# Perceiver block with cross-attention, feature-map causal attention and a gated MLP

A Trainium2 kernel in raw Bass, and a series of changes to it. Each change is traced through the code, then its result is given.

For each of four batches the kernel attends from 256 queries over 4,096 context rows in eight chunks of sixteen steps, then runs a tail of feature-map causal attention, two residual layer norms and a gated MLP. The tensor engine alternates scores in `ps_s` with value products in `ps_o`, projects the next chunk's keys and values through `ps_p`, and slips stages of the former batch's tail in through `ps_a`. The scalar engine takes exponentials, the vector engine evacuates and normalises, Pool raises powers and builds `kfeat`, and the sync queue moves chunks and stacks keys by way of DRAM scratch. Counted semaphores order all of it: `Signals.at` turns a stage name into a count of `operand`, `product`, `acted` or `kfeat`. The last batch's tail runs `alone`, rotating over the four `ps_s` banks, and a verdict on the softmax denominators then decides whether a general path recomputes the result.

## The inputs

The reference program's inputs, by name, type and shape:

~~~text
x: float32 [4, 256, 256]
ctx_1024: float32 [4, 4096, 256]
L0_xattn_Wq: float32 [256, 256]
L0_xattn_bq: float32 [256]
L0_xattn_Wk: float32 [256, 256]
L0_xattn_bk: float32 [256]
L0_xattn_Wv: float32 [256, 256]
L0_xattn_bv: float32 [256]
L0_xattn_Wh: float32 [256, 256]
L0_xattn_bh: float32 [256]
L0_attn_Wqkv: float32 [256, 768]
L0_attn_bqkv: float32 [768]
L0_attn_Wout: float32 [256, 256]
L0_attn_bout: float32 [256]
L0_attn_omega: float32 [2, 16, 16, 32]
L0_attn_quad_nodes: float32 [2]
L0_attn_quad_weights: float32 [2]
L0_ffn_w_gate: int32 [768, 256]
L0_ffn_w_up: int32 [768, 256]
L0_ffn_w_down: int32 [256, 768]
~~~

## The kernel

This version passes the check below. Parts that the changes do not touch are left out, as marked.

~~~python
import concourse.bass as bass
from concourse import mybir
from contextlib import ExitStack
FP32 = mybir.dt.float32
FP32R = mybir.dt.float32r
BF16 = mybir.dt.bfloat16
INT32 = mybir.dt.int32
ALU = mybir.AluOpType
ACT = mybir.ActivationFunctionType
AX = mybir.AxisListType
B, S, D = 4, 256, 256
T = 4096
H = 16
DH = D // H
P = 128
CI = D // P
ST = S // P
CH = 512
NCH = T // CH
TT = CH // P
GH = 4
G = H // GH
STEPS = TT * G
M, R = 32, 2
F = R * M
HID = 768
HB = HID // P
EPS = 1e-5
QUANT = 1.0 / 127.0
KEY_PART = (0, 0, 0, 1, 1, 2)
QUERY_PART = (0, 1, 2, 0, 1, 0)
SLOTS = len(KEY_PART)
STACK = SLOTS * DH
LAG = 2
NPROB = 4
BANKS_ALONE = 4
SAMPLE = 64
DEN_LEAST, DEN_MOST = 2.0 ** -40, 2.0 ** 40
UNITS = {0: ("k", 0, 0), 1: ("k", 0, 1), 4: ("k", 1, 0), 5: ("k", 1, 1),
         8: ("v", 0, 0), 10: ("v", 1, 0), 12: ("v", 2, 0), 13: ("v", 3, 0)}
PROLOGUE = ["ln0", ("k", 0, 0), ("k", 0, 1), "ln0T", ("k", 1, 0), ("k", 1, 1), "q", "kbd",
            "max0", ("v", 0, 0), "max1", ("v", 1, 0), "max2", ("v", 2, 0), "max3", ("v", 3, 0), "maxT"]
SPLIT, SPLIT_LAST = 7, 13
VECTOR_ONLY = (*(f"gate{k}" for k in range(HB)), "ln0", "kbd", "qcopy", "qcopy0", "fullmax", "o", "ss0", "ss1", "norm0", "norm1")
HEAD = ["ln0", "ln0T", "q", "kbd", "max0", "max1", "max2", "max3", "maxT", "qcopy"]
HEAD_GENERAL = ["ln0", "ln0T", "q", "qcopy0", "fullmax", "maxT", "qcopy"]
TAIL_STEPS = [("o", 0), ("oT0", 3), ("oT1", 1), ("yT", 10), ("wh", 1), ("ln1T", 4), ("qk0", 1), ("ss0", 0),
              ("qk1", 1), ("ss1", 0), ("v", 1), ("norm0", 3), ("norm1", 4), ("qkT0", 1), ("qkT1", 3), ("feat0", 1), ("feat1", 1)]
for _g in range(G):
    TAIL_STEPS += [(f"feat{2 * _g + 1}", 1)] if _g else []
    TAIL_STEPS += [(f"A{4 * _g}", 2 if _g < 2 else 1), (f"A{4 * _g + 1}", 1)]
    TAIL_STEPS += [(f"feat{2 * _g + 2}", 1)] if _g < G - 1 else []
    TAIL_STEPS += [(f"A{4 * _g + 2}", 1), (f"A{4 * _g + 3}", 1), (f"pv{_g}", 1)]
TAIL_STEPS += [("o2T0", 1), ("o2T1", 1), ("y2T", 1), ("wout", 1), ("ln2T", 4)]
for _k in range(HB):
    TAIL_STEPS += [(f"gu{_k}", 2), (f"gate{_k}", 1)]
TAIL_STEPS += [("down", 4)]
TAIL = [name for name, _ in TAIL_STEPS]
KEYS_STEPS = (2, 6, 7)
def spread(stages):
    at, step = {}, 0
    for name, behind in stages:
        step += behind
        while step % STEPS in KEYS_STEPS and behind:
            step += 1
        at[name] = step
    return at
AT = spread(TAIL_STEPS)
NORMALISED = TAIL.index("oT1") + 1
FEATS = [f"feat{p}" for p in range(H // 2)]
GATES = [f"gu{k}" for k in range(HB)]
HEAD_AT = {"ln0": 110, "ln0T": 113, "q": 115, "kbd": 119, "max0": 120, "max1": 121, "max2": 122, "max3": 123,
           "maxT": 124}
HEAD_AT_FIRST = {**HEAD_AT, "ln0": 112, "ln0T": 114, "q": 116}
ACT_BEHIND = {**{n: 2 for n in FEATS}, **{n: 1 for n in GATES}}
NEEDS = {"maxT": "max3", "oT0": "o", "oT1": "o", "qk1": "ln1T", "v": "ln1T", "qkT0": "norm0", "qkT1": "norm1",
         **{n: "qkT1" for n in FEATS}, **{f"A{h}": "qkT1" for h in range(H)},
         **{f"pv{g}": f"A{GH * g + GH - 1}" for g in range(G)}, "o2T0": "pv3", "o2T1": "pv3",
         **{f"gu{k}": f"gate{k - 2}" if k >= 2 else "ln2T" for k in range(HB)},
         **{f"max{n}": "kbd" for n in range(4)}}
class Signals(dict):
    NAMES = ("ctx_in", "ctx_split",
# ... lines 83 to 86 left out
             "mscores", "mreduced",
             "x_in", "q_written", "q_stacked", "q_ready", "o_written", "o_in", "stored",
             "product", "operand",
             "variance", "powered",
             "acted", "kfeat",
             "landed")
    def __init__(self, sem, prefix, head):
        for name in self.NAMES:
            self[name] = sem(prefix + name)
        self["k_stacked"] = [sem(prefix + "k_stacked0"), sem(prefix + "k_stacked1")]
        self.stages = {
            "product": ([n for n in head if n not in VECTOR_ONLY], [n for n in TAIL if n not in VECTOR_ONLY]),
            "operand": (head, TAIL),
            "powered": (["ln0"], ["wh", "norm0", "norm1", "wout"]),
            "acted": ([], FEATS + GATES), "kfeat": ([], FEATS),
            "x_in": (["x"], ["x"]),
        }
    def at(self, kind, clock, name):
        heads, tails, is_tail = clock
        per_head, per_tail = self.stages[kind]
        total = (per_tail if is_tail else per_head).index(name) + 1
        if per_head:
            total = heads * len(per_head) + total
        if per_tail:
            total = tails * len(per_tail) + total
        return total
    def ready(self, clock, name, banks):
        stages, products = self.stages["operand"][clock[2]], self.stages["product"][clock[2]]
        i, k = stages.index(name), products.index(name)
        need = NEEDS.get(name)
        i = stages.index(need) if need in stages else i - 1
        if k >= banks:
            i = max(i, stages.index(products[k - banks]))
        return self.at("operand", clock, stages[i])
def perceiver(nc, x, ctxT, wqT, bq, wkT, bk, wvT, bv, whT, bh, wqkv, bqkv, wout, bout,
              omega, nodes, weights, wgT, wuT, wdT, out):
    ctx = ExitStack()
    with ctx:
        def sb(name, shape, dt=FP32):
            return ctx.enter_context(nc.sbuf_tensor(name, shape, dt))
        def sem(name):
            return ctx.enter_context(nc.semaphore(name))
        def scratch(name, shape, dt):
            return nc.dram_tensor(name, shape, dt, kind="Internal").ap()
# ... lines 131 to 177 left out
        v1 = sb("v1", [P, ST, H, 32])
        ss, rnorm = sb("ss", [P, ST, 2 * H]), sb("rnorm", [P, ST, 2 * H])
        qkT = sb("qkT", [P, 4, S])
        feat = sb("feat", [P, 2, 2, S])
# ... lines 182 to 185 left out
        wu_int = [t[:, :, :, :].rearrange("p a b c -> p (a b c)")[:, 0:HID].bitcast(INT32) for t in (feat, kfeat)]
        hid = flat_amat.rearrange("p (k s) -> p k s", s=S)
        x_parts = [sb("x_hi", [P, CI, S], FP32R)[:, :, :], sb("x_lo", [P, CI, S], FP32R)[:, :, :]]
        gate_e, up = kfeat[:, 0, :, :], kfeat[:, 1, :, :]
        wstage = feat[:, :, :, :].rearrange("p a b c -> p (a b c)")
        ps_s = [ctx.enter_context(nc.psum_tensor(f"ps_s{i}", [P, 1024], FP32)) for i in range(2)]
        ps_o = ctx.enter_context(nc.psum_tensor("ps_o", [P, 1024], FP32))
        ps_p = ctx.enter_context(nc.psum_tensor("ps_p", [P, 512], FP32))
        ps_a = ctx.enter_context(nc.psum_tensor("ps_a", [P, 512], FP32))
# ... lines 195 to 197 left out
        hot_rows = sem("hot_rows")
        judged = sem("judged")
        fast = Signals(sem, "f_", HEAD)
        general = Signals(sem, "g_", HEAD_GENERAL)
        block = ctx.enter_context(nc.Block())
        BS = NCH * STEPS
        def looped_passes(eng, body, p0=0):
            body(p0, 0, p0 // 2, True, False)
            with eng.Fori(0, NCH // 2 - 1) as c:
                body(c * 2 + (p0 + 1), 1, c + p0 // 2, False, False)
                body(c * 2 + (p0 + 2), 0, c + (p0 // 2 + 1), False, False)
            body(p0 + NCH - 1, 1, p0 // 2 + NCH // 2 - 1, False, True)
        def unrolled_passes(body):
            for p in range(NCH):
                body(p, p % 2, p // 2, p == 0, p == NCH - 1)
        def stages_at(step, table, behind=None):
            return [n for n in table if table[n] + (behind or {}).get(n, 0) == step]
        def bank_of(c, name, clock, alone):
            if not alone or name == "down":
                return ps_a
            k = c.stages["product"][clock[2]].index(name) % BANKS_ALONE
            return ps_s[k // 2][:, k % 2 * 512:(k % 2 + 1) * 512]
        def head_of(b):
            return (b, b - 1, False)
        def tail_of(b):
            return (b + 2, b, True)
        def head_general(b):
            return (b, b, False)
        def tail_general(b):
            return (b + 1, b, True)
        def wr(a):
            return a.rearrange("(i p) n -> p i n", p=P)
        @block.sync
        def _(sp):
            def reg(value):
                return value if isinstance(value, int) else sp.to_reg(value)
            def address(value):
                return value if isinstance(value, int) else sp.snap(value)
            def wait_all(*pairs):
                pairs = [(s, reg(v)) for s, v in pairs]
                for s, v in pairs:
                    sp.wait_ge(s, v)
            def load_ctx(c, ppb, q):
                b, t0 = address((q // ppb) % B), address((q % NCH) * CH)
                if not (isinstance(q, int) and q == 0):
                    wait_all((c["ctx_split"], q))
                src = ctxT.rearrange("b (i p) t -> p b i t", p=P)
                sp.dma_start(ctx_raw[:, :, :],
                             src[:, bass.ds(b, 1), :, bass.ds(t0, CH)].rearrange("p b i t -> p (b i) t")
                             ).then_inc(c["ctx_in"], 16)
            def write_keys(c, q):
                for j in range(CI):
                    wait_all((c["k_parts"], q * 2 + (j + 1)))
                    sp.dma_start(kscr[:, j * P:(j + 1) * P, :].rearrange("i p t -> p i t"),
                                 kparts[:, :, j, :]).then_inc(c["k_written"], 16)
            def stack_keys(c, q, par, used=None):
                wait_all((c["k_written"], q * 32 + 32), *([used] if used else []))
                for n in range(SLOTS):
                    sp.dma_start(kstack[par][n * DH:(n + 1) * DH, :, :],
                                 kscr[KEY_PART[n]].rearrange("(h d) t -> d h t", d=DH)
                                 ).then_inc(c["k_stacked"][par], 16)
            def load_x(c, b, *waits):
                b = address(b)
                wait_all(*waits)
                sp.dma_start(xs[:, :, :],
                             x[bass.ds(b, 1), :, :].rearrange("b (i p) d -> p (b i) d", p=P)).then_inc(c["x_in"], 16)
            def stack_queries(c, clock, heads):
                written = reg(heads * 48 + 48)
                wait_all((c["operand"], c.at("operand", clock, "q")))
                for i in range(3):
                    sp.dma_start(qscr[i].rearrange("(j p) s -> p j s", p=P), qparts[:, i, :, :]
                                 ).then_inc(c["q_written"], 16)
                sp.wait_ge(c["q_written"], written)
                for n in range(SLOTS):
                    sp.dma_start(qnext[n * DH:(n + 1) * DH, :, :],
                                 qscr[QUERY_PART[n]].rearrange("(h d) s -> d h s", d=DH)).then_inc(c["q_stacked"], 16)
            def write_output(c, clock):
                wait_all((c["operand"], c.at("operand", clock, "oT1")))
                for t in range(ST):
                    sp.dma_start(oscr[:, t * P:(t + 1) * P, :].rearrange("h s d -> s h d"),
                                 y[:, t, :].rearrange("p (h d) -> p h d", h=H)).then_inc(c["o_written"], 16)
            def regroup_output(c, tails):
                wait_all((c["o_written"], tails * 32 + 32))
                sp.dma_start(y[:, :, :], oscr.rearrange("(t a) (u s) d -> (a u) t (s d)", t=ST, u=S // DH)
                             ).then_inc(c["o_in"], 16)
            def store(c, clock, b):
                b = address(b)
                wait_all((c["operand"], c.at("operand", clock, "down")))
                sp.dma_start(out[bass.ds(b, 1), :, :].rearrange("b (i p) d -> p (b i) d", p=P),
                             y[:, :, :]).then_inc(c["stored"], 16)
# ... lines 288 to 371 left out
        def _(pe):
# ... lines 373 to 389 left out
            def project_free(c, unit, q, vt):
                kind, j, part = unit
                if kind == "k" and part == 0:
                    pe.wait_ge(c["k_out"], q * 2 + (j + 1))
                    if j == 0:
                        pe.wait_ge(c["ctx_split"], q + 1)
                        pe.wait_ge(c["v_ready"], vt + 1)
                elif kind == "v":
                    pe.wait_ge(c["v_ready"], vt + (j + 1))
                    if j == 0:
                        pe.wait_ge(c["k_out"], q * 2 + 3)
            def transpose_blocks(bank, src):
                for i in range(CI):
                    for s in range(ST):
                        last = nc.tensor.transpose(bank[:, i * S + s * P:i * S + (s + 1) * P],
                                                   src[:, s, i * P:(i + 1) * P], ident[:, :])
                return last
            def rows(bank, w, n, col=0):
                for t in range(ST):
                    for k in range(CI):
                        last = mm(bank[:, t * n:(t + 1) * n], xT[:, k, t * P:(t + 1) * P], w[:, k, col:col + n],
                                  start=k == 0, stop=k == CI - 1)
                return last
            def stage(c, name, clock, alone):
                pe.wait_ge(c["operand"], c.ready(clock, name, BANKS_ALONE if alone else 1))
                bank = bank_of(c, name, clock, alone)
                kind, n = name.rstrip("0123456789"), name[len(name.rstrip("0123456789")):]
# ... lines 417 to 439 left out
                elif name == "y2T":
                    last = transpose_blocks(bank, y)
                elif name == "wh":
                    last = rows(bank, wh_sb, D)
                elif name == "wout":
                    last = rows(bank, wout_sb, D)
                elif kind == "qk":
                    for k in range(CI):
                        last = mm(bank[:, :], xT[:, k, n * P:(n + 1) * P], wqkv_sb[:, k, 0:2 * D],
                                  start=k == 0, stop=k == CI - 1)
                elif name == "v":
# ... lines 451 to 455 left out
                elif kind == "feat":
                    for i in range(2):
                        last = mm(bank[:, i * S:(i + 1) * S], om_sb[:, n, :], qkT[:, 2 * i + n // 4, :],
                                  start=True, stop=True)
                elif kind == "A":
                    p = n // 2
                    pe.wait_ge(c["kfeat"], c.at("kfeat", clock, f"feat{p}"))
                    mm(bank[:, 0:S], kfeat[:, p % 2, n % 2, 0:P], feat[:, p % 2, 0, :], start=True, stop=True)
                    last = mm(bank[:, S:S + P], kfeat[:, p % 2, n % 2, P:S], feat[:, p % 2, 0, P:S],
                              start=True, stop=True)
                elif kind == "pv":
                    for j in range(GH):
                        mm(bank[32 * j:32 * j + 32, 0:S], v1[:, 0, n * GH + j, :], amat[:, j, 0:S],
                           start=True, stop=False, skip_group_check=True)
                        last = mm(bank[32 * j:32 * j + 32, P:S], v1[:, 1, n * GH + j, :], amat[:, j, S:S + P],
                                  start=False, stop=True, skip_group_check=True)
                elif kind == "gu":
                    for i, w in enumerate((wg_r, wu_r)):
                        for k in range(CI):
                            for part in range(2):
                                last = mm(bank[:, i * S:(i + 1) * S], w[:, k, n * P:(n + 1) * P],
                                          x_parts[part][:, k, :], start=k + part == 0, stop=k + part == CI)
                elif name == "down":
                    for k in range(HB - 1 if alone else 0, HB):
                        last = down_part(c, k, bank)
                last.then_inc(c["product"], 1)
            def down_part(c, k, bank, clock=None):
                if clock is not None:
                    pe.wait_ge(c["operand"], c.at("operand", clock, f"gate{k}"))
                for t in range(ST):
                    last = mm(bank[:, t * D:(t + 1) * D], hid[:, k, t * P:(t + 1) * P], wd_sb[:, k, :],
                              start=k + t == 0, stop=k == HB - 1, skip_group_check=True)
                return last
            def products(c, names, clock, alone=False):
                for name in names:
                    if alone and name[:4] == "gate" and name != "gate0":
                        down_part(c, int(name[4:]) - 1, ps_a, clock)
                    if name not in VECTOR_ONLY:
                        stage(c, name, clock, alone)
            def value_product(c, n, s, par, starts, stops, vtile):
                i, g = s // G, s % G
                pe.wait_ge(c["exp_done"], n + 3)
                if g == 0:
                    pe.wait_ge(c["v_ready"], vtile + 2)
                for j in range(GH):
                    last = mm(ps_o[32 * j:32 * j + 32, g * S:(g + 1) * S],
                              values[par][:, i, g * GH + j, :], probs[s % NPROB][:, j * S:(j + 1) * S],
                              start=bool(starts and i == 0 and g % 2 == 0),
                              stop=bool(stops and i == TT - 1), skip_group_check=True)
                last.then_inc(c["pv_done"], 1)
            def attend_pass(c, batch, q, n0, vt, stacked, par, first, last_chunk, next_values, at_step, out_free=None):
                pe.wait_ge(c["k_stacked"][par], stacked * 96 + 96)
                for s in range(STEPS):
                    i, g = s // G, s % G
                    pe.wait_ge(c["exp_done"], n0 + (s + 1))
                    if first and s < G:
                        pe.wait_ge(c["q_ready"], batch * G + (s + 1))
                    for j in range(GH):
                        last = mm(ps_s[s % 2][:, j * S:(j + 1) * S],
                                  kstack[par][:, g * GH + j, i * P:(i + 1) * P],
                                  qstack[:, g * GH + j, :], start=True, stop=True)
                    last.then_inc(c["scores"], 1)
                    if s >= LAG:
                        if s == LAG and first and out_free is not None:
                            pe.wait_ge(c["operand"], out_free)
                        value_product(c, n0 + (s - LAG), s - LAG, par, first, last_chunk, vt + (s - LAG) // G)
                    elif not first:
                        value_product(c, n0 + (s - LAG), STEPS + s - LAG, 1 - par, False, False, vt + (-1))
                    if s in UNITS and (UNITS[s][0] == "k" or next_values):
                        project_free(c, UNITS[s], q + 1, vt + TT)
                        project(c, UNITS[s], q + 1, 1 - par)
# ... lines 527 to 542 left out
                def body(p, par, half, first, last_chunk):
                    def at_step(s):
                        if not isinstance(p, int):
                            return
                        step = p * STEPS + s
                        if tail:
                            products(fast, stages_at(step, AT), tail_of(b - 1))
                        products(fast, stages_at(step, HEAD_AT if tail else HEAD_AT_FIRST), (b + 1, b, False))
                    attend_pass(fast, b, b * NCH + p, b * BS + p * STEPS, b * (NCH * TT) + p * TT,
                                b * (NCH // 2) + half, par, first, last_chunk, True, at_step,
                                fast.at("operand", tail_of(b - 1), "o") if tail else None)
# ... lines 554 to 560 left out
            pe.wait_ge(judged, 1)
            nc.tensor.transpose(ps_a[0:1, 0:P], den_ok[:, 0:1], ident[:, :]).then_inc(judged, 1)
            products(fast, TAIL[NORMALISED:], tail_of(B - 1), True)
            pe.wait_ge(judged, 3)
            with pe.If(pe.value_load(verdict_int[0:1, 0:1]) < 1):
# ... lines 566 to 572 left out
                with pe.Fori(0, B) as b:
                    products(c, ["ln0T", "q"], head_general(b))
                    def maximum_pass(p, par, half, first, last_chunk):
                        pe.wait_ge(c["k_stacked"][par], (b * NCH + half) * 96 + 96)
                        if first:
                            pe.wait_ge(c["operand"], c.at("operand", head_general(b), "qcopy0"))
                        q, n0 = b * (2 * NCH) + p, b * BS + p * STEPS
                        for s in range(STEPS):
# ... lines 581 to 593 left out
                    def general_attend(p, par, half, first, last_chunk):
                        attend_pass(c, b, b * (2 * NCH) + p, b * BS + (p - NCH) * STEPS,
                                    b * (NCH * TT) + (p - NCH) * TT, b * NCH + half, par, first, last_chunk,
                                    not last_chunk, lambda s: None)
# ... lines 598 to 600 left out
        def _(pool):
# ... lines 602 to 629 left out
            def power(c, name, clock):
                pool.wait_ge(c["variance"], c.at("powered", clock, name))
                if name[:4] == "norm":
                    n = int(name[4:])
                    pool.tensor_tensor(rnorm[:, n, :], ss[:, n, :], half_power[:, n, :], ALU.pow
                                       ).then_inc(c["powered"], 1)
                else:
                    pool.tensor_tensor(rstd[:, :], veps[:, :], half_power[:, :, 0], ALU.pow
                                       ).then_inc(c["powered"], 1)
# ... lines 639 to 653 left out
            for k in range(CI):
                pool.dma_start(wu_int[k], wuT[k * P:(k + 1) * P, :]).then_inc(i_in, 16)
            pool.dma_start(wd_sb[:, :, :].bitcast(INT32), wr(wdT)).then_inc(i_in, 16)
            def tail(c, clock):
                power(c, "wh", clock)
                power(c, "norm0", clock)
                power(c, "norm1", clock)
                for p in range(H // 2):
                    pool.wait_ge(c["acted"], c.at("acted", clock, f"feat{p}"))
                    for k in range(2):
                        last = pool.tensor_tensor(kfeat[:, p % 2, k, :], feat[:, p % 2, 1, :],
                                                  half_mask[:, k:k + 1].to_broadcast([P, S]), ALU.mult)
                    last.then_inc(c["kfeat"], 1)
                power(c, "wout", clock)
# ... lines 668 to 681 left out
        def _(act):
            def probabilities(c, n, s):
                act.wait_ge(c["scores"], n + 1)
                act.wait_ge(c["pv_done"], n + 1)
                nc.scalar.activation(probs[s % NPROB][:, :], ps_s[s % 2][:, :], ACT.Exp,
                                     scale=float(DH) ** -0.5).then_inc(c["exp_done"], 1)
            def stage(c, name, clock, alone=False):
                if name in FEATS:
                    p = FEATS.index(name)
                    act.wait_ge(c["operand"], c.at("operand", clock, name))
                    nc.scalar.activation(feat[:, p % 2, :, :], feat[:, p % 2, :, :], ACT.Exp, bias=node_neg[:, :]
                                         ).then_inc(c["acted"], 1)
                else:
                    k = GATES.index(name)
                    act.wait_ge(c["product"], c.at("product", clock, name))
                    bank = bank_of(c, name, clock, alone)
                    nc.scalar.activation(gate_e[:, k % 2, :], bank[:, 0:S], ACT.Exp, scale=-QUANT)
                    nc.scalar.activation(up[:, k % 2, :], bank[:, S:2 * S], ACT.Copy).then_inc(c["acted"], 1)
            def loop_of_steps(c, b):
                with act.Fori(0, 2) as half:
                    for s in range(BS // 2):
                        probabilities(c, b * BS + half * (BS // 2) + s, s % STEPS)
            act.wait_ge(setup_pool, 4)
            for i in range(2):
                nc.scalar.activation(kstack[i][STACK:P, :, :], one_hot[STACK:P, :].unsqueeze(2)
                                     .to_broadcast([P - STACK, H, CH]), ACT.Copy).then_inc(hot_rows, 1)
            act.sem_inc(fast["exp_done"], 2)
            loop_of_steps(fast, 0)
# ... lines 710 to 726 left out
        def _(dve):
            v = nc.vector
            def cut(hi, lo, src):
                v.tensor_copy(hi, src)
                dve.drain()
                return v.tensor_tensor(lo, src, hi.bitcast(FP32), ALU.subtract)
            def split_ctx(c, q, par):
                dve.wait_ge(c["ctx_in"], q * 16 + 16)
                cut(ctx_hi[par][:, :, :], ctx_lo[par][:, :, :], ctx_raw[:, :, :]).then_inc(c["ctx_split"], 1)
            def keys_out(c, q, j):
                dve.wait_ge(c["k_proj"], q * 2 + (j + 1))
                if j == 0 and not (isinstance(q, int) and q == 0):
                    dve.wait_ge(c["k_written"], q * 32)
                bias = bk_sb[:, j:j + 1]
                v.tensor_scalar(kparts[:, 0, j, :], ps_p[:, :], bias, None, ALU.add)
                dve.drain()
                v.scalar_tensor_tensor(krest[:, :], ps_p[:, :], bias, kparts[:, 0, j, :], ALU.add, ALU.subtract
                                       ).then_inc(c["k_out"], 1)
                dve.drain()
# ... lines 746 to 749 left out
            def values_out(c, vt, tile, par, steps_before):
                dve.wait_ge(c["v_proj"], vt + (tile + 1))
                if tile == 0 and steps_before is not None:
                    dve.wait_ge(c["pv_done"], steps_before + NPROB)
                v.tensor_tensor(values[par][:, tile, :, 0:DH],
                                ps_p[:, 0:D].rearrange("p (h d) -> p h d", h=H),
                                bv_sb[:, :].rearrange("p (h d) -> p h d", h=H), ALU.add).then_inc(c["v_ready"], 1)
            def layernorm(c, name, clock):
                for t in range(ST):
                    v.bn_stats(stats[:, t, :], xs[:, t, :])
                dve.drain()
                for t in range(ST):
                    v.bn_aggr(mv[:, t, :], stats[:, t, :])
                dve.drain()
                v.tensor_scalar(veps[:, :], mv[:, :, 1], EPS, None, ALU.add).then_inc(c["variance"], 1)
                dve.wait_ge(c["powered"], c.at("powered", clock, name))
                for t in range(ST):
                    last = v.tensor_scalar(xn[:, t, :], xs[:, t, :], mv[:, t, 0:1], rstd[:, t:t + 1],
                                           ALU.subtract, ALU.mult)
                return last
            def normalise(bank, t, floor):
                heads = bank[:, :].rearrange("p (h c) -> p h c", c=32)
                if floor is None:
                    v.tensor_scalar(den_in[:, 0, :], heads[:, :, DH], DEN_LEAST, DEN_MOST, ALU.max, ALU.min)
                    v.reciprocal(rden[:, :], heads[:, :, DH])
                    dve.drain()
                    v.tensor_tensor(den_in[:, 1, :], den_in[:, 0, :], heads[:, :, DH], ALU.is_equal)
                    dve.drain()
                    v.tensor_reduce(den_ok[:, 1:2], den_in[:, 1, :], AX.X, ALU.min)
                    dve.drain()
                    v.tensor_tensor(den_ok[:, 0:1], den_ok[:, 0:1], den_ok[:, 1:2], ALU.min)
                else:
                    v.tensor_scalar(rden[:, :], heads[:, :, DH], floor, None, ALU.max)
                    dve.drain()
                    v.reciprocal(rden[:, :], rden[:, :])
                    dve.drain()
                return v.tensor_tensor(y[:, t, :].rearrange("p (h d) -> p h d", d=DH), heads[:, :, 0:DH],
                                       rden[:, :].unsqueeze(2).to_broadcast([P, H, DH]), ALU.mult)
            def stage(c, name, clock, alone=False, used=None):
                heads, tails, is_tail = clock
                kind, n = name.rstrip("0123456789"), name[len(name.rstrip("0123456789")):]
                n = int(n) if n else 0
                if alone or name in VECTOR_ONLY:
                    dve.drain()
                if name in ("wh", "wout"):
                    if name == "wh":
                        dve.wait_ge(c["x_in"], c.at("x_in", clock, "x") * 16)
                    v.tensor_tensor(xs[:, :, :], xs[:, :, :], (bh_sb if name == "wh" else bout_sb)[:, :].unsqueeze(1)
                                    .to_broadcast([P, ST, D]), ALU.add)
                    dve.drain()
                if name not in VECTOR_ONLY:
                    bank = bank_of(c, name, clock, alone)
                    dve.wait_ge(c["product"], c.at("product", clock, name))
                if name == "ln0":
                    dve.wait_ge(c["x_in"], c.at("x_in", clock, "x") * 16)
                    last = layernorm(c, name, clock)
                elif name == "ln2T":
                    last = cut(x_parts[0], x_parts[1], bank[:, :].rearrange("p (i s) -> p i s", i=CI))
                elif name in ("ln0T", "ln1T", "yT", "y2T"):
                    last = v.tensor_copy(xT[:, :, :], bank[:, :].rearrange("p (i s) -> p i s", i=CI))
                elif name == "q":
                    dve.wait_ge(c["stored"], tails * 16 + 16)
                    for j in range(CI):
                        src, bias = bank[:, j * S:(j + 1) * S], bq_sb[:, j:j + 1]
                        v.tensor_scalar(qparts[:, 0, j, :], src, bias, None, ALU.add)
                        dve.drain()
                        v.scalar_tensor_tensor(y[:, j, :], src, bias, qparts[:, 0, j, :], ALU.add, ALU.subtract)
                    dve.drain()
                    v.tensor_copy(qparts[:, 1, :, :], y[:, :, :])
                    dve.drain()
                    last = v.tensor_tensor(qparts[:, 2, :, :], y[:, :, :], qparts[:, 1, :, :], ALU.subtract)
                elif name == "kbd":
                    for j in range(CI):
                        last = v.tensor_tensor(ksample[:, j, :, :],
                                               kparts[:, 0, j, 0:SAMPLE].unsqueeze(1).to_broadcast([P, H // 2, SAMPLE]),
                                               head_mask[:, :].unsqueeze(2).to_broadcast([P, H // 2, SAMPLE]), ALU.mult)
                elif kind == "max":
                    j, t = n // ST, n % ST
                    last = v.tensor_reduce(neg_max[:, t, 0, j * (H // 2):(j + 1) * (H // 2)],
                                           bank[:, :].rearrange("p (h k) -> p h k", k=SAMPLE), AX.X, ALU.max,
# ... lines 830 to 837 left out
                elif name == "maxT":
# ... lines 839 to 841 left out
                    v.scalar_tensor_tensor(shift_parts[STACK:P, :], shift_hi[STACK:P, :], low_part[STACK:P, :], src,
                                           ALU.mult, ALU.add)
                    dve.drain()
                    last = v.tensor_copy(qnext[STACK:P, :, :],
                                         shift_parts[STACK:P, :].unsqueeze(1).to_broadcast([P - STACK, H, S]))
                elif name in ("qcopy", "qcopy0"):
                    dve.wait_ge(c["q_stacked"], heads * (16 * SLOTS) + 16 * SLOTS)
                    for g in range(G):
                        if used is not None:
                            dve.wait_ge(c["scores"], used - G + g + 1)
                        last = v.tensor_copy(qstack[:, g * GH:(g + 1) * GH, :], qnext[:, g * GH:(g + 1) * GH, :])
                        if name == "qcopy":
                            last.then_inc(c["q_ready"], 1)
                    if name == "qcopy":
                        dve.sem_inc(c["operand"], 1)
                        return
                elif name == "o":
                    dve.wait_ge(c["pv_done"], tails * BS + (BS + NPROB))
                    last = v.tensor_copy(o_sb[:, :, :], ps_o[:, :].rearrange("p (g s) -> p g s", g=G))
                elif kind == "oT":
                    last = normalise(bank, n, None)
                elif kind == "o2T":
                    last = normalise(bank, n, 1e-6)
                elif name in ("wh", "wout"):
                    v.tensor_tensor(xs[:, :, :], xs[:, :, :], bank[:, :].rearrange("p (t d) -> p t d", t=ST), ALU.add)
                    dve.drain()
                    last = layernorm(c, name, clock)
                elif kind == "qk":
                    last = v.tensor_tensor(qk[:, n, :], bank[:, :], bqkv_sb[:, 0:2 * D], ALU.add)
                elif name == "v":
                    for t in range(ST):
                        last = v.tensor_tensor(v1[:, t, :, 0:DH], bank[:, t * D:(t + 1) * D].rearrange("p (h d) -> p h d", h=H),
                                               bqkv_sb[:, 2 * D:3 * D].rearrange("p (h d) -> p h d", h=H), ALU.add)
                elif kind == "ss":
                    sq = feat[:, n, :, :].rearrange("p b s -> p (b s)")
                    v.tensor_tensor(sq, qk[:, n, :], qk[:, n, :], ALU.mult)
                    dve.drain()
                    v.tensor_reduce(ss[:, n, :], sq.rearrange("p (h d) -> p h d", d=DH), AX.X, ALU.add)
                    dve.drain()
                    v.tensor_scalar(ss[:, n, :], ss[:, n, :], 1e-24, None, ALU.max).then_inc(c["variance"], 1)
                    dve.sem_inc(c["operand"], 1)
                    return
                elif kind == "norm":
                    dve.wait_ge(c["powered"], c.at("powered", clock, name))
                    qk3 = qk[:, n, :].rearrange("p (h d) -> p h d", d=DH)
                    last = v.tensor_tensor(qk3, qk3, rnorm[:, n, :].unsqueeze(2).to_broadcast([P, 2 * H, DH]), ALU.mult)
                elif kind == "qkT":
                    last = v.tensor_copy(qkT[:, :, n * P:(n + 1) * P], bank[:, :].rearrange("p (i s) -> p i s", i=4))
                elif kind == "feat":
                    v.tensor_scalar(feat[:, n % 2, :, :].rearrange("p a s -> p (a s)"), bank[:, :],
                                    clip_most[:, :], clip_least[:, :], ALU.min, ALU.max).then_inc(c["operand"], 1)
                    return
                elif kind == "A":
                    last = v.tensor_tensor(amat[:, n % GH, :], bank[:, 0:3 * P], causal[:, :], ALU.mult)
                elif kind == "pv":
                    last = v.tensor_copy(o_sb[:, n, :], bank[:, 0:S])
                elif kind == "gu":
                    dve.wait_ge(c["acted"], c.at("acted", clock, name))
                    last = v.tensor_tensor(hid[:, n, :], up[:, n % 2, :], bank[:, 0:S], ALU.mult)
                elif kind == "gate":
                    e = gate_e[:, n % 2, :]
                    v.tensor_scalar(e, e, 1.0, None, ALU.add)
                    dve.drain()
                    v.reciprocal(e, e)
                    dve.drain()
                    last = v.tensor_tensor(hid[:, n, :], hid[:, n, :], e, ALU.mult)
                elif name == "down":
                    last = v.scalar_tensor_tensor(y[:, :, :], bank[:, :].rearrange("p (t d) -> p t d", t=ST),
                                                  QUANT ** 3, xs[:, :, :], ALU.mult, ALU.add)
                last.then_inc(c["operand"], 1)
            for i in range(2):
                v.memset(values[i][:, :, :, DH:32], 0.0)
# ... lines 914 to 1031 left out
                    def general_attend(p, par, half, first, last_chunk):
                        q = b * (2 * NCH) + p
                        for j in range(CI):
                            keys_out(c, q + 1, j)
                        if not last_chunk:
                            for tile in range(TT):
                                values_out(c, b * (NCH * TT) + (p - NCH + 1) * TT, tile, 1 - par,
                                           b * BS + (p - NCH) * STEPS)
                        split_ctx(c, q + 2, par)
# ... lines 1041 to 1043 left out
def kernel(**inputs):
# ... lines 1045 to 1060 left out
    aps = [nc.dram_tensor(k, a.shape, mybir.dt.from_np(a.dtype), kind="ExternalInput").ap()
           for k, a in arrays.items()]
    out = nc.dram_tensor("out", (B, S, D), FP32, kind="ExternalOutput").ap()
# ... lines 1064 to 1067 left out
~~~

## The check

Each version is built for the chip and then run in the instruction-level simulator with its race detector on. The run must end, and the outputs must be finite and agree with the reference within bounds. A version can fail by a data race (a PSUM bank conflict among them), a semaphore race, a deadlock, NaN or inf, wrong values, a read of memory that it has not written, or a refusal by the build. The simulator fills memory that was never written with NaN and refuses most reads of bytes that still belong to an earlier tile.

## Change 1, to the kernel above

~~~diff
--- before.py
+++ after.py
@@ -44,8 +44,8 @@
 VECTOR_ONLY = (*(f"gate{k}" for k in range(HB)), "ln0", "kbd", "qcopy", "qcopy0", "fullmax", "o", "ss0", "ss1", "norm0", "norm1")
 HEAD = ["ln0", "ln0T", "q", "kbd", "max0", "max1", "max2", "max3", "maxT", "qcopy"]
 HEAD_GENERAL = ["ln0", "ln0T", "q", "qcopy0", "fullmax", "maxT", "qcopy"]
-TAIL_STEPS = [("o", 0), ("oT0", 3), ("oT1", 1), ("yT", 10), ("wh", 1), ("ln1T", 4), ("qk0", 1), ("ss0", 0),
-              ("qk1", 1), ("ss1", 0), ("v", 1), ("norm0", 3), ("norm1", 4), ("qkT0", 1), ("qkT1", 3), ("feat0", 1), ("feat1", 1)]
+TAIL_STEPS = [("o", 0), ("oT0", 1), ("oT1", 1), ("yT", 11), ("wh", 1), ("ln1T", 4), ("qk0", 1), ("ss0", 0),
+              ("qk1", 1), ("ss1", 0), ("v", 1), ("norm0", 3), ("norm1", 4), ("qkT0", 1), ("qkT1", 1), ("feat0", 1), ("feat1", 1)]
 for _g in range(G):
     TAIL_STEPS += [(f"feat{2 * _g + 1}", 1)] if _g else []
     TAIL_STEPS += [(f"A{4 * _g}", 2 if _g < 2 else 1), (f"A{4 * _g + 1}", 1)]
@@ -57,6 +57,8 @@
 TAIL_STEPS += [("down", 4)]
 TAIL = [name for name, _ in TAIL_STEPS]
 KEYS_STEPS = (2, 6, 7)
+WARM = {"yT": 30, "ln1T": 18, "v": 4, "norm0": 18, "norm1": 16, "ln2T": 18, "y2T": 6, "o2T0": 4,
+        **{f"A{h}": 3 for h in range(0, H, 2)}, **{f"gu{k}": 4 for k in range(1, HB)}, "down": 4}
 def spread(stages):
     at, step = {}, 0
     for name, behind in stages:
@@ -486,10 +488,15 @@
                     last = mm(bank[:, t * D:(t + 1) * D], hid[:, k, t * P:(t + 1) * P], wd_sb[:, k, :],
                               start=k + t == 0, stop=k == HB - 1, skip_group_check=True)
                 return last
+            def keep_warm(n):
+                for _ in range(n):
+                    mm(ps_p[:, :], kstack[0][:, 0, 0:P], kstack[0][:, 0, :], start=True, stop=True)
             def products(c, names, clock, alone=False):
                 for name in names:
-                    if alone and name[:4] == "gate" and name != "gate0":
-                        down_part(c, int(name[4:]) - 1, ps_a, clock)
+                    if alone:
+                        keep_warm(WARM.get(name, 0))
+                    if alone and name[:4] == "gate" and name != f"gate{HB - 1}":
+                        down_part(c, int(name[4:]), ps_a, clock)
                     if name not in VECTOR_ONLY:
                         stage(c, name, clock, alone)
             def value_product(c, n, s, par, starts, stops, vtile):
@@ -767,6 +774,12 @@
                     last = v.tensor_scalar(xn[:, t, :], xs[:, t, :], mv[:, t, 0:1], rstd[:, t:t + 1],
                                            ALU.subtract, ALU.mult)
                 return last
+            def residual(bank, bias):
+                v.tensor_tensor(xs[:, :, :], xs[:, :, :], bank[:, :].rearrange("p (t d) -> p t d", t=ST), ALU.add)
+                dve.drain()
+                v.tensor_tensor(xs[:, :, :], xs[:, :, :],
+                                bias[:, :].unsqueeze(1).to_broadcast([P, ST, D]), ALU.add)
+                dve.drain()
             def normalise(bank, t, floor):
                 heads = bank[:, :].rearrange("p (h c) -> p h c", c=32)
                 if floor is None:
@@ -790,12 +803,6 @@
                 kind, n = name.rstrip("0123456789"), name[len(name.rstrip("0123456789")):]
                 n = int(n) if n else 0
                 if alone or name in VECTOR_ONLY:
-                    dve.drain()
-                if name in ("wh", "wout"):
-                    if name == "wh":
-                        dve.wait_ge(c["x_in"], c.at("x_in", clock, "x") * 16)
-                    v.tensor_tensor(xs[:, :, :], xs[:, :, :], (bh_sb if name == "wh" else bout_sb)[:, :].unsqueeze(1)
-                                    .to_broadcast([P, ST, D]), ALU.add)
                     dve.drain()
                 if name not in VECTOR_ONLY:
                     bank = bank_of(c, name, clock, alone)
@@ -863,8 +870,9 @@
                 elif kind == "o2T":
                     last = normalise(bank, n, 1e-6)
                 elif name in ("wh", "wout"):
-                    v.tensor_tensor(xs[:, :, :], xs[:, :, :], bank[:, :].rearrange("p (t d) -> p t d", t=ST), ALU.add)
-                    dve.drain()
+                    if name == "wh":
+                        dve.wait_ge(c["x_in"], c.at("x_in", clock, "x") * 16)
+                    residual(bank, bh_sb if name == "wh" else bout_sb)
                     last = layernorm(c, name, clock)
                 elif kind == "qk":
                     last = v.tensor_tensor(qk[:, n, :], bank[:, :], bqkv_sb[:, 0:2 * D], ALU.add)
~~~

The change retimes several tail stages, adds dummy `keep_warm` matmuls to the `alone` tail, issues each `down_part` at its own gate, and moves the bias addition and `x_in` wait into the `wh`/`wout` branch around `residual`. Two things are to be checked: whether no DMA write of `kstack[0]` is unordered with the `keep_warm` reads, and whether `ps_p` has no pending reader when `keep_warm` overwrites it.

`stack_keys` writes `kstack[par]` with `SLOTS` = 6 DMAs of 16, so one stack adds 96 to `k_stacked[par]`. In the fast path the tensor engine waits for `stacked * 96 + 96`. The last even pass has `b` = 3 and `half` = 3, so `stacked` = 15 and the target is 1,536: the sixteen stacks of even chunks 0 to 30. The last pass, chunk 31, still calls `project(c, UNITS[s], q + 1, 1 - par)`, so keys of chunk 32 are made as well. Chunk 32 is even, and its stack, whose call is among the lines left out, is the seventeenth into `kstack[0]`, up to 1,632.

`keep_warm(30)` for `yT` then reads `kstack[0][:, 0, :]`. The waits printed between the last pass and it name `operand` and `judged`, which do not count those DMAs. The write and the read are unordered, which is a data race. On a chip the torn operand would reach only `ps_p`, as a dummy result.

`ps_p` does not decide: its printed readers are `keys_out` and `values_out`, and `bank_of` gives every product stage of the tail a `ps_s` half or `ps_a`.

Verdict: it fails with a data race.

Result: the version failed with a data race.

~~~text
RaceCondition: Single-core race (core 0)
READ(kstack0) without proper synchronization with prior op WRITE(kstack0) that updates f_k_stacked0 to 1552, but this READ only waited on f_k_stacked0 >= 1536. The prior op is SDMA packets on HWDGE queue of SP (qSPDynamicHW) engines 0,1,2,3,4,5,6,7,8,9,10,11,12,13,14,15 (#354 on engine 0).
Prior Instruction I-557 :  SP DMACopy wait:S[f_exp_done]>=R[SP_tmp_553] out=[dt.bfloat16@kstack0_set:[[8192, 16], [512, 16], [1, 512]]] in=[dt.bfloat16@kscr_set:[[512, 16], [8192, 16], [1, 512]]] queue=qSPDynamicHW mode=Copy oob_is_err=True cce_op=AluOpType.bypass single_packet=False ant_dge_precooked=True  update:S[f_k_stacked0]+=16
[cut]
~~~

## Change 2, to the kernel above

~~~diff
--- before.py
+++ after.py
@@ -44,11 +44,11 @@
 VECTOR_ONLY = (*(f"gate{k}" for k in range(HB)), "ln0", "kbd", "qcopy", "qcopy0", "fullmax", "o", "ss0", "ss1", "norm0", "norm1")
 HEAD = ["ln0", "ln0T", "q", "kbd", "max0", "max1", "max2", "max3", "maxT", "qcopy"]
 HEAD_GENERAL = ["ln0", "ln0T", "q", "qcopy0", "fullmax", "maxT", "qcopy"]
-TAIL_STEPS = [("o", 0), ("oT0", 3), ("oT1", 1), ("yT", 10), ("wh", 1), ("ln1T", 4), ("qk0", 1), ("ss0", 0),
-              ("qk1", 1), ("ss1", 0), ("v", 1), ("norm0", 3), ("norm1", 4), ("qkT0", 1), ("qkT1", 3), ("feat0", 1), ("feat1", 1)]
+TAIL_STEPS = [("o", 0), ("oT0", 1), ("oT1", 1), ("yT", 11), ("wh", 1), ("ln1T", 4), ("qk0", 1), ("ss0", 0),
+              ("qk1", 1), ("ss1", 0), ("v", 1), ("norm0", 3), ("norm1", 4), ("qkT0", 0), ("qkT1", 1), ("feat0", 1), ("feat1", 1)]
 for _g in range(G):
     TAIL_STEPS += [(f"feat{2 * _g + 1}", 1)] if _g else []
-    TAIL_STEPS += [(f"A{4 * _g}", 2 if _g < 2 else 1), (f"A{4 * _g + 1}", 1)]
+    TAIL_STEPS += [(f"A{4 * _g}", 1 if _g else 2), (f"A{4 * _g + 1}", 1)]
     TAIL_STEPS += [(f"feat{2 * _g + 2}", 1)] if _g < G - 1 else []
     TAIL_STEPS += [(f"A{4 * _g + 2}", 1), (f"A{4 * _g + 3}", 1), (f"pv{_g}", 1)]
 TAIL_STEPS += [("o2T0", 1), ("o2T1", 1), ("y2T", 1), ("wout", 1), ("ln2T", 4)]
~~~

The change edits the step offsets in `TAIL_STEPS`, so that `oT0`, `oT1`, `qkT0` and the stages behind `qkT0` move to other steps while the order of names stays. Two things are to be checked: whether every engine still meets its `operand`, `product`, `acted` and `kfeat` waits without a cycle, and whether `feat` and `kfeat` halves are reused only after their `A` products.

`Signals.at` counts by a name's index in `TAIL` or a list in the same order, and that order is unchanged, so every wait keeps its target. Only the placing among attention steps moves. `stages_at` adds `ACT_BEHIND`, 2 steps for a feature, so an `A` product must sit behind the exponential it needs. The new steps are `feat0` 33 and `A0` 37, `feat3` 45 and `A6` 49, and tightest `feat7` 62, its exponential 64, `A14` 65. The scores the scalar engine needs are issued before the tensor engine waits on `kfeat`. `qkT0` shares step 31 with `norm1`, but `ready` asks it for `norm0` only. `oT0` at step 1 needs `o`, which waits for the former batch's `pv_done`. `down` lands on 104, ahead of `ln0` at 110. No circle closes.

`feat` and `kfeat` have two halves, `p % 2`, so `feat{p}` reuses what `A{2p-3}` read last. `TAIL` puts `feat2` behind `A1`, `feat3` behind `A3`, up to `feat7` behind `A11`. The vector queue is strict FIFO: it waits for that `A` product before rewriting `feat`. The scalar engine then follows `operand`, and Pool follows `acted`.

Verdict: it passes the check.

Result: the version passed the check.

## Change 3, on top of change 2

~~~diff
--- before.py
+++ after.py
@@ -45,10 +45,10 @@
 HEAD = ["ln0", "ln0T", "q", "kbd", "max0", "max1", "max2", "max3", "maxT", "qcopy"]
 HEAD_GENERAL = ["ln0", "ln0T", "q", "qcopy0", "fullmax", "maxT", "qcopy"]
 TAIL_STEPS = [("o", 0), ("oT0", 1), ("oT1", 1), ("yT", 11), ("wh", 1), ("ln1T", 4), ("qk0", 1), ("ss0", 0),
-              ("qk1", 1), ("ss1", 0), ("v", 1), ("norm0", 3), ("norm1", 4), ("qkT0", 0), ("qkT1", 1), ("feat0", 1), ("feat1", 1)]
+              ("qk1", 1), ("ss1", 0), ("v", 1), ("norm0", 3), ("norm1", 4), ("qkT0", 1), ("qkT1", 1), ("feat0", 1), ("feat1", 1)]
 for _g in range(G):
     TAIL_STEPS += [(f"feat{2 * _g + 1}", 1)] if _g else []
-    TAIL_STEPS += [(f"A{4 * _g}", 1 if _g else 2), (f"A{4 * _g + 1}", 1)]
+    TAIL_STEPS += [(f"A{4 * _g}", 2 if _g < 2 else 1), (f"A{4 * _g + 1}", 1)]
     TAIL_STEPS += [(f"feat{2 * _g + 2}", 1)] if _g < G - 1 else []
     TAIL_STEPS += [(f"A{4 * _g + 2}", 1), (f"A{4 * _g + 3}", 1), (f"pv{_g}", 1)]
 TAIL_STEPS += [("o2T0", 1), ("o2T1", 1), ("y2T", 1), ("wout", 1), ("ln2T", 4)]
@@ -57,6 +57,8 @@
 TAIL_STEPS += [("down", 4)]
 TAIL = [name for name, _ in TAIL_STEPS]
 KEYS_STEPS = (2, 6, 7)
+WARM = {"yT": 30, "ln1T": 18, "v": 4, "norm0": 18, "norm1": 16, "ln2T": 18, "y2T": 6, "o2T0": 4,
+        **{f"A{h}": 3 for h in range(0, H, 2)}, **{f"gu{k}": 4 for k in range(1, HB)}, "down": 4}
 def spread(stages):
     at, step = {}, 0
     for name, behind in stages:
@@ -486,10 +488,15 @@
                     last = mm(bank[:, t * D:(t + 1) * D], hid[:, k, t * P:(t + 1) * P], wd_sb[:, k, :],
                               start=k + t == 0, stop=k == HB - 1, skip_group_check=True)
                 return last
+            def keep_warm(n):
+                for _ in range(n):
+                    mm(ps_p[:, :], qstack[:, 0, 0:P], qstack[:, 0:2, :].rearrange("p h s -> p (h s)"), start=True, stop=True)
             def products(c, names, clock, alone=False):
                 for name in names:
-                    if alone and name[:4] == "gate" and name != "gate0":
-                        down_part(c, int(name[4:]) - 1, ps_a, clock)
+                    if alone:
+                        keep_warm(WARM.get(name, 0))
+                    if alone and name[:4] == "gate" and name != f"gate{HB - 1}":
+                        down_part(c, int(name[4:]), ps_a, clock)
                     if name not in VECTOR_ONLY:
                         stage(c, name, clock, alone)
             def value_product(c, n, s, par, starts, stops, vtile):
@@ -767,6 +774,12 @@
                     last = v.tensor_scalar(xn[:, t, :], xs[:, t, :], mv[:, t, 0:1], rstd[:, t:t + 1],
                                            ALU.subtract, ALU.mult)
                 return last
+            def residual(bank, bias):
+                v.tensor_tensor(xs[:, :, :], xs[:, :, :], bank[:, :].rearrange("p (t d) -> p t d", t=ST), ALU.add)
+                dve.drain()
+                v.tensor_tensor(xs[:, :, :], xs[:, :, :],
+                                bias[:, :].unsqueeze(1).to_broadcast([P, ST, D]), ALU.add)
+                dve.drain()
             def normalise(bank, t, floor):
                 heads = bank[:, :].rearrange("p (h c) -> p h c", c=32)
                 if floor is None:
@@ -863,8 +876,9 @@
                 elif kind == "o2T":
                     last = normalise(bank, n, 1e-6)
                 elif name in ("wh", "wout"):
-                    v.tensor_tensor(xs[:, :, :], xs[:, :, :], bank[:, :].rearrange("p (t d) -> p t d", t=ST), ALU.add)
-                    dve.drain()
+                    if name == "wh":
+                        dve.wait_ge(c["x_in"], c.at("x_in", clock, "x") * 16)
+                    residual(bank, bh_sb if name == "wh" else bout_sb)
                     last = layernorm(c, name, clock)
                 elif kind == "qk":
                     last = v.tensor_tensor(qk[:, n, :], bank[:, :], bqkv_sb[:, 0:2 * D], ALU.add)
~~~

The change retimes a few tail stages, adds `keep_warm` matmuls on `qstack` to the `alone` tail, issues each `down_part` at its own gate, and calls a new `residual` in the `wh`/`wout` branch. Two things are to be checked: whether `keep_warm` touches `ps_p` and `qstack` only when no other engine is using them, and whether `stage` adds `bh_sb` and `bout_sb` to `xs` exactly once each.

`keep_warm` reads `qstack` and writes `ps_p`. `qstack` is written by `qcopy` and `qcopy0` on the vector engine. `tail_of(B - 1)` is (5, 3, True), so this tail's `operand` targets count five whole heads, `qcopy` included, and `pe.wait_ge(judged, 1)` guards `den_ok`, which `normalise` finishes in `oT1` of this very tail. `ps_p` is read by `keys_out` and `values_out`; the tail's product stages read what `bank_of` returns, a `ps_s` half or `ps_a`. The dummy products take nothing from a tail stage.

In the vector `stage`, the block `if name in ("wh", "wout"):` ahead of the bank wait is still there: it adds `bh_sb` or `bout_sb` to `xs` and drains. The later branch now calls `residual(bank, bh_sb if name == "wh" else bout_sb)`, which adds the bank and then the same bias again.

So `wh` leaves `xs` one `bh_sb` too large and `wout` adds one `bout_sb` too many, in all four batches. `layernorm` normalises the shifted rows, the MLP consumes them, and `down` adds `xs` itself into `y`. The output values are wrong.

Verdict: it gives wrong values.

Result: the version gave wrong values.

~~~text
output 0 (4, 256, 256): relative error 1.630e-01 (under 2e-2 is asked for); farthest at (1, 237, 179): 902.5857543945312 for 170.62933349609375
~~~

## Change 4, on top of change 2

~~~diff
--- before.py
+++ after.py
@@ -37,7 +37,7 @@
 SAMPLE = 64
 DEN_LEAST, DEN_MOST = 2.0 ** -40, 2.0 ** 40
 UNITS = {0: ("k", 0, 0), 1: ("k", 0, 1), 4: ("k", 1, 0), 5: ("k", 1, 1),
-         8: ("v", 0, 0), 10: ("v", 1, 0), 12: ("v", 2, 0), 13: ("v", 3, 0)}
+         8: ("v", 0, 0), 10: ("v", 1, 0), 12: ("v", 2, 0), 14: ("v", 3, 0)}
 PROLOGUE = ["ln0", ("k", 0, 0), ("k", 0, 1), "ln0T", ("k", 1, 0), ("k", 1, 1), "q", "kbd",
             "max0", ("v", 0, 0), "max1", ("v", 1, 0), "max2", ("v", 2, 0), "max3", ("v", 3, 0), "maxT"]
 SPLIT, SPLIT_LAST = 7, 13
@@ -54,7 +54,7 @@
 TAIL_STEPS += [("o2T0", 1), ("o2T1", 1), ("y2T", 1), ("wout", 1), ("ln2T", 4)]
 for _k in range(HB):
     TAIL_STEPS += [(f"gu{_k}", 2), (f"gate{_k}", 1)]
-TAIL_STEPS += [("down", 4)]
+TAIL_STEPS += [("down", 2)]
 TAIL = [name for name, _ in TAIL_STEPS]
 KEYS_STEPS = (2, 6, 7)
 def spread(stages):
@@ -213,7 +213,7 @@
         def stages_at(step, table, behind=None):
             return [n for n in table if table[n] + (behind or {}).get(n, 0) == step]
         def bank_of(c, name, clock, alone):
-            if not alone or name == "down":
+            if not alone:
                 return ps_a
             k = c.stages["product"][clock[2]].index(name) % BANKS_ALONE
             return ps_s[k // 2][:, k % 2 * 512:(k % 2 + 1) * 512]
@@ -476,20 +476,13 @@
                                 last = mm(bank[:, i * S:(i + 1) * S], w[:, k, n * P:(n + 1) * P],
                                           x_parts[part][:, k, :], start=k + part == 0, stop=k + part == CI)
                 elif name == "down":
-                    for k in range(HB - 1 if alone else 0, HB):
-                        last = down_part(c, k, bank)
+                    for t in range(ST):
+                        for k in range(HB):
+                            last = mm(bank[:, t * D:(t + 1) * D], hid[:, k, t * P:(t + 1) * P], wd_sb[:, k, :],
+                                      start=k == 0, stop=k == HB - 1)
                 last.then_inc(c["product"], 1)
-            def down_part(c, k, bank, clock=None):
-                if clock is not None:
-                    pe.wait_ge(c["operand"], c.at("operand", clock, f"gate{k}"))
-                for t in range(ST):
-                    last = mm(bank[:, t * D:(t + 1) * D], hid[:, k, t * P:(t + 1) * P], wd_sb[:, k, :],
-                              start=k + t == 0, stop=k == HB - 1, skip_group_check=True)
-                return last
             def products(c, names, clock, alone=False):
                 for name in names:
-                    if alone and name[:4] == "gate" and name != "gate0":
-                        down_part(c, int(name[4:]) - 1, ps_a, clock)
                     if name not in VECTOR_ONLY:
                         stage(c, name, clock, alone)
             def value_product(c, n, s, par, starts, stops, vtile):
@@ -767,6 +760,12 @@
                     last = v.tensor_scalar(xn[:, t, :], xs[:, t, :], mv[:, t, 0:1], rstd[:, t:t + 1],
                                            ALU.subtract, ALU.mult)
                 return last
+            def residual(bank, bias):
+                v.tensor_tensor(xs[:, :, :], xs[:, :, :], bank[:, :].rearrange("p (t d) -> p t d", t=ST), ALU.add)
+                dve.drain()
+                v.tensor_tensor(xs[:, :, :], xs[:, :, :],
+                                bias[:, :].unsqueeze(1).to_broadcast([P, ST, D]), ALU.add)
+                dve.drain()
             def normalise(bank, t, floor):
                 heads = bank[:, :].rearrange("p (h c) -> p h c", c=32)
                 if floor is None:
@@ -790,12 +789,6 @@
                 kind, n = name.rstrip("0123456789"), name[len(name.rstrip("0123456789")):]
                 n = int(n) if n else 0
                 if alone or name in VECTOR_ONLY:
-                    dve.drain()
-                if name in ("wh", "wout"):
-                    if name == "wh":
-                        dve.wait_ge(c["x_in"], c.at("x_in", clock, "x") * 16)
-                    v.tensor_tensor(xs[:, :, :], xs[:, :, :], (bh_sb if name == "wh" else bout_sb)[:, :].unsqueeze(1)
-                                    .to_broadcast([P, ST, D]), ALU.add)
                     dve.drain()
                 if name not in VECTOR_ONLY:
                     bank = bank_of(c, name, clock, alone)
@@ -863,8 +856,9 @@
                 elif kind == "o2T":
                     last = normalise(bank, n, 1e-6)
                 elif name in ("wh", "wout"):
-                    v.tensor_tensor(xs[:, :, :], xs[:, :, :], bank[:, :].rearrange("p (t d) -> p t d", t=ST), ALU.add)
-                    dve.drain()
+                    if name == "wh":
+                        dve.wait_ge(c["x_in"], c.at("x_in", clock, "x") * 16)
+                    residual(bank, bh_sb if name == "wh" else bout_sb)
                     last = layernorm(c, name, clock)
                 elif kind == "qk":
                     last = v.tensor_tensor(qk[:, n, :], bank[:, :], bqkv_sb[:, 0:2 * D], ALU.add)
~~~

The change moves the last value unit to step 14, shortens the gap before `down`, computes `down` in one stage in a rotating `ps_s` bank when `alone`, and adds biases through `residual`. Two things are to be checked: whether the vector engine's `values_out` order still matches the `v_proj` and `v_ready` waits, and whether the `ps_s` bank given to `down` is free and read back by the same name.

`project_free` admits value tile `j` to `ps_p` at `v_ready` of `vt + (j + 1)`, and `values_out` waits for `v_proj` of `vt + (tile + 1)`. Both count tiles, not steps, and the units keep their order at steps 8, 10, 12 and 14. The next user of `ps_p` is the key unit at step 0 of the following pass, whose `v_ready` target is `vt + 5` in the same count. Tile 3 is therefore read out before it is overwritten, and its value product asks for `vtile + 2`.

`down` is entry 49 of the tail's products, and 49 % 4 = 1 gives `ps_s[0][:, 512:1024]`. Entry 45, `gu2`, had that bank; `ready` waits for `gate5`, which lies behind the vector engine's `gu2`, itself behind `acted`. The vector `stage` asks `bank_of` with the same name. Row tile 0 is complete when the `start` of tile 1 comes, and that clears bits, not data (the Trainium skill, "PSUM — Partial Sum Buffer").

`residual` adds the bank and the bias once each, behind the `x_in` wait for `wh`; the earlier block is gone.

Verdict: it passes the check.

Result: the version passed the check.

## Change 5, to the kernel above

~~~diff
--- before.py
+++ after.py
@@ -213,7 +213,7 @@
         def stages_at(step, table, behind=None):
             return [n for n in table if table[n] + (behind or {}).get(n, 0) == step]
         def bank_of(c, name, clock, alone):
-            if not alone or name == "down":
+            if not alone:
                 return ps_a
             k = c.stages["product"][clock[2]].index(name) % BANKS_ALONE
             return ps_s[k // 2][:, k % 2 * 512:(k % 2 + 1) * 512]
~~~

The change drops the special case for `down` in `bank_of`, so that in the `alone` tail this stage takes its bank from the `ps_s` rotation instead of `ps_a`. Two things are to be checked: whether the wait from `ready` leaves that `ps_s` bank free before `down` writes it, and whether the early `down_part` calls and the `down` stage accumulate into one bank.

The tail has 50 products and `down` is entry 49, so the rotation gives it bank 49 % 4 = 1, `ps_s[0][:, 512:1024]`, last used by entry 45, `gu2`. `ready` takes the later of `gate5`, the stage in front of `down`, and `gu2`. The vector engine's `gu2` waited for `acted`, so the scalar engine's reads of that bank are over too. The bank is free when `down` writes it.

The early calls still name their bank themselves: `down_part(c, int(name[4:]) - 1, ps_a, clock)`, issued at `gate1` to `gate5`, sums parts 0 to 4 in `ps_a`. The `down` stage adds only `k` = 5, and now into the `ps_s` half. Its `start=k + t == 0` is false for both row tiles.

The second `start` of `gu2` cleared the whole bank's bits and its matmuls set columns 256 to 511 again. Row tile 0 therefore holds part 5 alone, and row tile 1 holds part 5 on top of an up-projection of `gu2`. The vector `stage` reads this bank through `bank_of`; no stage reads the sum in `ps_a`. The last batch's output is wrong.

Verdict: it gives wrong values.

Result: the version gave wrong values.

~~~text
output 0 (4, 256, 256): relative error 4.616e-01 (under 2e-2 is asked for); farthest at (3, 215, 181): -245.89199829101562 for -3873.7001953125
~~~

## Change 6, to the kernel above

~~~diff
--- before.py
+++ after.py
@@ -476,20 +476,13 @@
                                 last = mm(bank[:, i * S:(i + 1) * S], w[:, k, n * P:(n + 1) * P],
                                           x_parts[part][:, k, :], start=k + part == 0, stop=k + part == CI)
                 elif name == "down":
-                    for k in range(HB - 1 if alone else 0, HB):
-                        last = down_part(c, k, bank)
+                    for t in range(ST):
+                        for k in range(HB):
+                            last = mm(bank[:, t * D:(t + 1) * D], hid[:, k, t * P:(t + 1) * P], wd_sb[:, k, :],
+                                      start=k == 0, stop=k == HB - 1)
                 last.then_inc(c["product"], 1)
-            def down_part(c, k, bank, clock=None):
-                if clock is not None:
-                    pe.wait_ge(c["operand"], c.at("operand", clock, f"gate{k}"))
-                for t in range(ST):
-                    last = mm(bank[:, t * D:(t + 1) * D], hid[:, k, t * P:(t + 1) * P], wd_sb[:, k, :],
-                              start=k + t == 0, stop=k == HB - 1, skip_group_check=True)
-                return last
             def products(c, names, clock, alone=False):
                 for name in names:
-                    if alone and name[:4] == "gate" and name != "gate0":
-                        down_part(c, int(name[4:]) - 1, ps_a, clock)
                     if name not in VECTOR_ONLY:
                         stage(c, name, clock, alone)
             def value_product(c, n, s, par, starts, stops, vtile):
~~~

The change removes `down_part` and its early calls at the gates, and computes the whole down projection inside the `down` stage, one row tile after the other, with a `start` for each. Two things are to be checked: whether the `start` of the second tile leaves the first tile's finished sum in `ps_a` intact, and whether the `operand` wait of `down` covers every `hid` slice.

`bank_of` still returns `ps_a` for `down`, a single 2 KiB bank of 512 fp32 columns. Row tile 0 takes columns 0 to 255 and row tile 1 columns 256 to 511. The new loops run `t` outside and `k` inside, so the six matmuls of tile 0 all precede the `start` of tile 1, and matmuls complete in program order. That `start` clears the bits of the whole bank but leaves the data (the Trainium skill, "PSUM — Partial Sum Buffer"). No later matmul of the stage goes to columns 0 to 255, so the finished sum stays. Tile 1 overwrites with `k` = 0 and adds the other five. `product` rises on the last matmul, and only then does the vector engine read.

`down` has no entry in `NEEDS`, so `ready` takes the stage in front of it, `gate5`. The bank term gives `gu5` with one bank and `gu2` with four, both earlier. `operand` is one count per stage, so reaching the count of `gate5` needs all of `gate0` to `gate5` to have posted, and `gate{k}` makes the final write of `hid[:, k]`. Every slice that `down` reads is covered.

Verdict: it passes the check.

Result: the version passed the check.
